# A change to a kernel

A Trainium2 kernel in raw Bass for eight cores. Each change is traced through the code before it is run; then its result is given, and at the end why.

## The inputs

From the reference program:

~~~python
kernel_name = 'mk_adj_resnorm_d1_adj_r2_81babd'
_drawn_inputs = setup_inputs
def setup_inputs(seed: int=0):
    np.random.seed(seed)
    _w = jnp.asarray
    def _rec_inputs():
        import jax
        import jax.numpy as jnp
        _gk = jax.random.key(seed)
        x = -0.000929 + 1 * jax.random.normal(jax.random.fold_in(_gk, 1), (2048, 256), jnp.float32)
        _w = (1.0 + jnp.arange(2048, dtype=jnp.float32)) ** (-0.5)
        _w = _w / _w.mean()
        _pij = jnp.clip(0.0078125 * _w[:, None] * _w[None, :], 0.0, 1.0)
        _a = jax.random.uniform(jax.random.fold_in(_gk, 2), (2048, 2048)) < _pij
        _af = _a.astype(jnp.float32)
        _af = _af * jax.random.uniform(jax.random.fold_in(_gk, 3), (2048, 2048), jnp.float32, 0.05, 5.22011)
        adj = _af
        return (x, adj)
    x, adj = _rec_inputs()
    def _L0_gnn_setup():
        import jax, jax.numpy as jnp
        import numpy as np
        N = 1024
        HID = 256
        H = 8
        key = jax.random.key(seed)
        ks = jax.random.split(key, 8)
        x = jax.random.normal(ks[0], (N, HID), dtype=jnp.float32)
        sp = jax.random.normal(ks[1], (N, N), dtype=jnp.float32)
        zero_mask = jax.random.uniform(ks[2], (N, N)) < 0.2
        spatial_encoding = jnp.where(zero_mask, 0.0, sp)
        edge_encoding = jax.random.normal(ks[3], (N, N), dtype=jnp.float32)
        s = 1.0 / np.sqrt(HID)
        Wq = jax.random.normal(ks[4], (HID, HID * H), dtype=jnp.float32) * s
        Wk = jax.random.normal(ks[5], (HID, HID * H), dtype=jnp.float32) * s
        Wv = jax.random.normal(ks[6], (HID, HID * H), dtype=jnp.float32) * s
        Wout = jax.random.normal(ks[7], (HID * H, HID), dtype=jnp.float32) * (1.0 / np.sqrt(HID * H))
        return {'x': x, 'spatial_encoding': spatial_encoding, 'edge_encoding': edge_encoding, 'Wq': Wq, 'Wk': Wk, 'Wv': Wv, 'Wout': Wout}
    _L0_gnn_all = _L0_gnn_setup()
    _L0_gnn_in = {k: v for k, v in _L0_gnn_all.items() if k in ('Wq', 'Wk', 'Wv', 'Wout')}
    del _L0_gnn_all
    return {'x': x, 'adj': adj, 'L0_gnn_Wq': _L0_gnn_in['Wq'], 'L0_gnn_Wk': _L0_gnn_in['Wk'], 'L0_gnn_Wv': _L0_gnn_in['Wv'], 'L0_gnn_Wout': _L0_gnn_in['Wout']}
def setup_inputs(seed=0):
    import zlib
    import numpy as np
    out = dict(_drawn_inputs(seed))
    spreads = {}
    factors = {}
    for name, (base, spread) in spreads.items():
        noise = np.random.default_rng([zlib.crc32(name.encode()), seed]).standard_normal(out[name].shape)
        drawn = base * np.exp(spread * noise) if base else spread * noise
        out[name] = jnp.asarray(drawn.astype(out[name].dtype))
    for name, factor in factors.items():
        out[name] = (out[name] * factor).astype(out[name].dtype)
    return out
~~~

## The kernel

This version passes the check below. Parts that the changes do not touch are left out, as marked.

~~~python
from contextlib import ExitStack
import concourse.bass as bass
from concourse import mybir
F32 = mybir.dt.float32
F32R = mybir.dt.float32r
ALU = mybir.AluOpType
ACT = mybir.ActivationFunctionType
AX = mybir.AxisListType
CORES = 8
P = 128
BANK = 512
MASKED = -1000000.0
EPS = 1e-5
def build_program(n, d, H):
    nc = bass.Bass("TRN2", target_bir_lowering=False, dynamic_dma_scratch_size=8192)
    R = n // H
    T = d // P
    ST = R // P
    CP = H // 2
    PAIRS = H // 2
    ITEMS = PAIRS * CP
    WIDE = ST * 2 * R
    HALF_SCALE = 0.5 * float(d) ** -0.5
    assert T == 2 and ST == 2 and 2 * R == BANK and 2 * d == BANK and H == CORES and CP == 4
# ... lines 25 to 31 left out
    wout = dram("wout", [H, P, T, d])
    x_first = dram("x_first", [T, P, 2 * R])
    x_t = dram("x_t", [PAIRS - 1, P, T * 2 * R])
    x_n = dram("x_n", [PAIRS, P, 2 * ST * d])
    adj_t = dram("adj_t", [CP, P, ST * 2 * R])
    x_res = dram("x_res", [P, ST, d])
    out = dram("out", [P, ST, d], "ExternalOutput")
    ctx = ExitStack()
    def sb(name, shape, dt=F32):
        return ctx.enter_context(nc.sbuf_tensor(name, shape, dt))
# ... lines 42 to 47 stand in the diff
    qk_hi, qk_lo = sb("qk_hi", [P, 2, 2, 2, R], F32R), sb("qk_lo", [P, 2, 2, 2, R], F32R)
    z_hi, z_lo = sb("z_hi", [P, 2, 2, 2, R], F32R), sb("z_lo", [P, 2, 2, 2, R], F32R)
    logits = [sb(f"logits{u}", [P, WIDE]) for u in range(LOGITS)]
    p_hi = [sb(f"p_hi{h}", [P, ST, BANK], F32R) for h in range(2)]
    p_lo = [sb(f"p_lo{h}", [P, ST, BANK], F32R) for h in range(2)]
    xa_hi, xa_lo = sb("xa_hi", [P, WIDE], F32R), sb("xa_lo", [P, WIDE], F32R)
    xb_hi, xb_lo = sb("xb_hi", [P, WIDE], F32R), sb("xb_lo", [P, WIDE], F32R)
# ... lines 55 to 66 stand in the diff
    eps, std, rstd = sb("eps", [P, 1]), sb("std", [P, ST]), sb("rstd", [P, ST])
    table_warm = sb("table_warm", [P, 2])
    wq_raw, wq_hi, wq_lo = wo_raw, wo_hi, wo_lo
    wk_raw = [raw[:, :].rearrange("p (k t e) -> p k t e", k=2, t=T) for raw in logits[LOGITS - CP:]]
# ... lines 71 to 77 stand in the diff
    wq_in, wk_in = [sem(f"wq_in{e}") for e in range(T)], [sem(f"wk_in{piece}") for piece in range(CP + 2)]
    adj_in, wv_in = [sem(f"adj_in{c}") for c in range(CP)], [sem(f"wv_in{c}") for c in range(CP)]
    first_xt_in = [sem(f"first_xt_in{e}") for e in range(T)]
    xt_in, xn_in, wo_in, res_in = sem("xt_in"), sem("xn_in"), sem("wo_in"), sem("res_in")
    const_steps = sem("const_steps")
    wq_hi_ready, wq_lo_ready = sem("wq_hi_ready"), sem("wq_lo_ready")
    wk_hi_ready, wk_lo_ready = sem("wk_hi_ready"), sem("wk_lo_ready")
    filled, evicted = sem("filled"), sem("evicted")
    mk_hi_ready, q_hi_ready, z_hi_ready = sem("mk_hi_ready"), sem("q_hi_ready"), sem("z_hi_ready")
    second_filled, block_hi_ready, second_lo_ready = sem("second_filled"), sem("block_hi_ready"), sem("second_lo_ready")
    first_xt_hi, first_xt_lo = sem("first_xt_hi"), sem("first_xt_lo")
    wv_hi_ready, wv_lo_ready = sem("wv_hi_ready"), sem("wv_lo_ready")
    xt_hi_ready, xt_lo_ready = sem("xt_hi_ready"), sem("xt_lo_ready")
# ... lines 91 to 108 stand in the diff
    stored = sem("stored")
    Z_LAG, O_LAG = CP, CP + 1
    LAST = PAIRS - 1
    BY_DVE = ITEMS - CP
    BY_POOL_TILES = 2 * BY_DVE
    STEPS = 2 * CP
# ... lines 115 to 164 left out
    def tile_no(i, h):
        return 2 * i + h
    def logits_of(i, h):
        return logits[tile_no(i, h) % LOGITS]
    def sums_after(i):
        p, c = divmod(i, CP)
        return p * (2 * CP - 1) + 2 * c + 1
# ... lines 172 to 177 stand in the diff
        return ps[:, 2 * s + h, 0:d]
    def last_y_no(s, h):
        return 2 * LAST + 2 * s + h
    block = ctx.enter_context(nc.Block())
    @block.sync
    def _(sp):
        def load_first_xt(e):
            half = slice(e * BANK, (e + 1) * BANK)
# ... lines 186 to 199 left out
        def load_wk(piece):
# ... lines 201 to 203 left out
            elif c == 0:
# ... lines 205 to 229 left out
        for p in range(1, PAIRS):
# ... lines 231 to 238 left out
            else:
                load_xn(p)
                for h in range(2 * p - 2, H):
# ... lines 242 to 247 left out
    def _(pe):
# ... lines 249 to 251 left out
        def warm_up():
            pe.wait_ge(const_steps, 2)
            for _ in range(WARM_UPS):
                pe.matmul(ps_m[:, 0:P], ident[:, :], ident[:, :], start=True, stop=True)
            pe.wait_ge(wk_in[0], 16)
            for _ in range(WARM_UPS // 4):
                pe.matmul(ps_m[:, 0:P], ident[:, :], ident[:, :], start=True, stop=True)
# ... lines 259 to 328 left out
        def s_product(i, h, s, a, b, e, **kw):
            p = i // CP
            return pe.matmul(half_of(fill("s", i, h), s), xt_cut(p, a)[:, e, h * R + s * P:h * R + (s + 1) * P],
# ... lines 332 to 354 left out
        def stage_z_high(i, h):
# ... lines 356 to 359 left out
            pe.wait_ge(p_hi_ready, tile_no(i, h) + 1)
# ... lines 361 to 366 left out
        def stage_z_low(i, h):
            pe.wait_ge(p_lo_ready, tile_no(i, h) + 1)
# ... lines 369 to 379 left out
        def stage_o_high(i, k):
# ... lines 381 to 383 left out
            elif c == k == 0:
# ... lines 385 to 408 left out
            for k in range(2):
                for e in range(T):
                    done = o_product(i, k, t, 0, 1, e, start=False, stop=k == 1 and e == T - 1)
            done.then_inc(o_ps, 1)
# ... lines 413 to 456 stand in the diff
        def stage_y(p, h):
            pe.wait_ge(o_lo_ready, p + 1)
            pe.wait_ge(wo_lo_ready, 2 * p + h + 1)
            for s in range(ST):
# ... lines 461 to 467 left out
        def stage_last_y():
            pe.wait_ge(wo_lo_ready, H)
# ... lines 470 to 499 left out
        stage_q(1, 0)
        stage_m(3)
        stage_s(0, 0)
        stage_q(1, 1)
# ... lines 504 to 511 stand in the diff
        transpose_keymax(0, 0)
        stage_s(CP, 0)
        spread_maxes(0, 0)
        stage_s(CP, 1)
        transpose_keymax(0, 1)
        stage_q_high(CP + 1, 0)
        spread_maxes(0, 1)
# ... lines 519 to 524 left out
        stage_s(CP + 1, 1)
        stage_o(0, 1)
        stage_z(1, 0)
        stage_z(1, 1)
# ... lines 529 to 539 stand in the diff
            if c == 0:
                stage_y(p - 2, 0)
            stage_s(g, 1)
# ... lines 543 to 561 stand in the diff
        stage_z_low(i, 1)
        stage_s_high(g, 1)
        spread_maxes(LAST, 0)
        stage_s_low(g, 1)
# ... lines 566 to 569 left out
        spread_maxes(LAST, 1)
        stage_z_low(BY_DVE, 0)
        stage_y(LAST - 1, 0)
        stage_y(LAST - 1, 1)
        stage_z(BY_DVE, 1)
        for i in range(BY_DVE + 1, ITEMS):
            for j in range(2):
# ... lines 577 to 583 stand in the diff
    def _(act):
        def cut_wq(e):
            act.wait_ge(wq_in[e], 16)
            act.activation(wq_hi[:, e, :], wq_raw[:, e, :], ACT.Copy).then_inc(wq_hi_ready, 1)
        def cut_wk(piece):
# ... lines 589 to 593 left out
            act.activation(wk_hi[c % 2][:, blocks, es], wk_raw[c][:, blocks, es], ACT.Copy).then_inc(wk_hi_ready, 1)
        def cut_first_m(k):
# ... lines 596 to 600 left out
            act.activation(m_hi[:, 0, :, cols], first_m(k)[:, :, cols], ACT.Copy,
                           scale=HALF_SCALE).then_inc(block_hi_ready, 1)
        def cut_m(c):
            act.wait_ge(filled, fill("m", c) + 1)
            for half, banks in parts_of(fill("m", c)):
                done = act.activation(m_hi[:, c, half, :], ps[:, banks, :], ACT.Copy, scale=HALF_SCALE)
            done.then_inc(mk_hi_ready, 1)
        def cut_wv(c):
            act.wait_ge(wv_in[c], 16)
            act.activation(wv_hi[:, c, :, :].rearrange("p t e -> p (t e)"), wv_raw[c][:, :],
                           ACT.Copy).then_inc(wv_hi_ready, 1)
        def cut_first_xt(e):
            half = slice(e * BANK, (e + 1) * BANK)
            act.wait_ge(first_xt_in[e], 16)
            act.activation(xa_hi[:, half], staging[:, half], ACT.Copy).then_inc(first_xt_hi, 1)
        def cut_xt(p):
# ... lines 617 to 619 left out
            act.activation(xt_of(p)[0][:, :], staging[:, :], ACT.Copy).then_inc(xt_hi_ready, 1)
        def cut_xn(p):
# ... lines 622 to 626 left out
            act.activation(xa_hi[:, :], staging[:, :], ACT.Copy).then_inc(xn_hi_ready, 1)
        def cut_wo(p, h):
# ... lines 629 to 631 left out
            elif h == 0:
                act.wait_ge(y_ps, 2 * p - 1)
            elif p == LAST:
# ... lines 635 to 639 left out
            act.activation(wo_cut(p, h, 0), wo_raw[:, :, :], ACT.Copy).then_inc(wo_hi_ready, 1)
        def cut_q(i, k):
            f = fill("q", i, k)
            act.wait_ge(filled, f + 1)
            if i >= 2:
                before = {2: 0, 3: 1, 4: 2, 5: 4}.get(i, i - 1)
                act.wait_ge(filled, fill("s", before, 1) + 1)
            for half, banks in parts_of(f):
# ... lines 648 to 667 stand in the diff
            else:
                act.wait_ge(last_shifted, tile_no(i, h) - BY_POOL_TILES + 1)
            if i:
                act.wait_ge(filled, fill("z", i - 1, h) + 1)
            act.activation(p_hi[h][:, :, :].rearrange("p s e -> p (s e)"), logits_of(i, h)[:, :], ACT.Exp,
                           scale=2.0).then_inc(p_hi_ready, 1)
        def exps(i, h):
            act.wait_ge(p_hi_ready, tile_no(i, h) + 1)
            act.activation(logits_of(i, h)[:, :], logits_of(i, h)[:, :], ACT.Exp, scale=2.0).then_inc(exp_ready, 1)
        def cut_z(i, h):
# ... lines 678 to 681 left out
            elif 0 < i <= BY_DVE:
                act.wait_ge(o_ps, 2 * i)
            for half, banks in parts_of(f):
                done = act.activation(z_of(i)[0][:, half, :, h, :],
                                      ps[:, banks, :].rearrange("p t (k r) -> p t k r", k=2), ACT.Copy)
            done.then_inc(z_hi_ready, 1)
        def cut_o(p):
# ... lines 689 to 691 left out
            act.activation(o_cut(p, 0).rearrange("p t h r -> p t (h r)"), ps_o[:, :, :],
                           ACT.Copy).then_inc(o_hi_ready, 1)
        def cut_last_o(t):
            act.wait_ge(o_ps, 2 * (ITEMS - 1) + t + 1)
            act.activation(o_cut(LAST, 0)[:, t, :, :].rearrange("p h r -> p (h r)"), ps_o[:, t, :],
                           ACT.Copy).then_inc(o_hi_ready, 1)
        for e in range(T):
# ... lines 699 to 705 stand in the diff
        cut_wq(1)
        cut_wk(2)
        cut_first_m(0)
        for e in range(T):
# ... lines 710 to 723 left out
        for r in range(2, CP + 1):
            cut_q(r, 0)
            if r < CP:
                cut_wv(2 * (r - 2))
# ... lines 728 to 738 stand in the diff
        cut_q(CP + 1, 1)
        cut_z(0, 0)
        cut_z(0, 1)
        high_p(1, 0)
        exps(1, 0)
        high_p(1, 1)
        exps(1, 1)
        cut_z(1, 0)
# ... lines 747 to 758 stand in the diff
                high_p(i, 1)
                exps(i, 1)
                cut_q(g, 1)
                cut_o(p - 2)
                cut_wo(p - 2, 1)
            else:
# ... lines 765 to 767 left out
                exps(i, 0)
                cut_q(g, 0)
                high_p(i, 1)
                exps(i, 1)
# ... lines 772 to 778 stand in the diff
        high_p(i, 0)
        exps(i, 0)
        cut_q(g, 0)
# ... lines 782 to 788 stand in the diff
        high_p(BY_DVE, 0)
        exps(BY_DVE, 0)
        cut_o(LAST - 1)
# ... lines 792 to 801 left out
            if i == BY_DVE + 1:
                cut_wo(LAST, 0)
            cut_z(i, 0)
# ... lines 805 to 811 stand in the diff
        for s in range(ST):
            act.wait_ge(moments_ready, s + 1)
            act.activation(std[:, s:s + 1], moments[:, s, 1:2], ACT.Sqrt, bias=eps[:, :]).then_inc(std_ready, 1)
    @block.gpsimd
    def _(pool):
        def cut_xt(p):
            pool.wait_ge(xt_hi_ready, p)
            if p > 1:
                pool.wait_ge(max_steps[1], maxes_after(p * CP - 1))
            pool.tensor_tensor(xt_of(p)[1][:, :], staging[:, :], xt_of(p)[0][:, :],
                               ALU.subtract).then_inc(xt_lo_ready, 1)
        def cut_xn(p):
            pool.wait_ge(xn_hi_ready, p + 1)
            pool.tensor_tensor(xa_lo[:, :], staging[:, :], xa_hi[:, :], ALU.subtract).then_inc(xn_lo_ready, 1)
        def cut_wo(p, h):
            pool.wait_ge(wo_hi_ready, 2 * p + h + 1)
            pool.tensor_tensor(wo_cut(p, h, 1), wo_raw[:, :, :], wo_cut(p, h, 0),
                               ALU.subtract).then_inc(wo_lo_ready, 1)
        def cut_wv(c):
            pool.wait_ge(max_steps[c % 2], maxes_after(1 + c // 2))
            pool.wait_ge(masks_joined, 2 * CP - 1)
            pool.wait_ge(bias_ready, c + 1)
            pool.wait_ge(wv_hi_ready, c + 1)
            pool.tensor_tensor(wv_lo[:, c, :, :].rearrange("p t e -> p (t e)"), wv_raw[c][:, :],
                               wv_hi[:, c, :, :].rearrange("p t e -> p (t e)"),
                               ALU.subtract).then_inc(wv_lo_ready, 1)
        def make_mask(c):
            pool.wait_ge(adj_in[c], 16)
            pool.tensor_scalar(masks[c], bias[:, c, :], 0.0, None, ALU.is_equal).then_inc(mask_ready, 1)
# ... lines 841 to 861 stand in the diff
            total, prob = p_sum[h], logits_of(i, h)
            if i >= BY_DVE:
                pool.wait_ge(p_lo_ready, tile_no(i, h) + 1)
# ... lines 865 to 877 stand in the diff
                           pattern=[[-1, P]], channel_multiplier=1).then_inc(const_steps, 1)
        pool.memset(eps[:, :], EPS)
        pool.memset(ones[:, :], 1.0).then_inc(const_steps, 1)
# ... lines 881 to 891 left out
        pool.wait_ge(shifted, 2)
        sum_probs(0, 0)
# ... lines 894 to 896 left out
        sum_probs(0, 1)
        sum_probs(1, 0)
        sum_probs(1, 1)
        for g in range(CP + 2, ITEMS):
# ... lines 901 to 906 left out
            sum_probs(i, 0)
            if c == 0:
                cut_xn(p - 1)
            sum_probs(i, 1)
# ... lines 911 to 915 left out
        sum_probs(BY_DVE, 0)
        cut_wo(LAST - 1, 1)
        sum_probs(BY_DVE, 1)
        for i in range(BY_DVE + 1, ITEMS):
            sum_probs(i, 0)
            if i < ITEMS - 1:
                sum_probs(i, 1)
# ... lines 923 to 926 left out
    def _(dve):
        def cut_wq(e):
            dve.wait_ge(wq_hi_ready, e + 1)
            dve.tensor_tensor(wq_lo[:, e, :], wq_raw[:, e, :], wq_hi[:, e, :], ALU.subtract).then_inc(wq_lo_ready, 1)
        def cut_wk(piece):
            c, blocks, es = wk_pieces[piece]
            dve.wait_ge(wk_hi_ready, piece + 1)
            dve.tensor_tensor(wk_lo[c % 2][:, blocks, es], wk_raw[c][:, blocks, es], wk_hi[c % 2][:, blocks, es],
                              ALU.subtract).then_inc(wk_lo_ready, 1)
        def cut_first_m(k):
            cols = slice(k * d, (k + 1) * d)
            dve.wait_ge(block_hi_ready, k + 1)
            dve.scalar_tensor_tensor(m_lo[:, 0, :, cols], first_m(k)[:, :, cols], HALF_SCALE, m_hi[:, 0, :, cols],
                                     ALU.mult, ALU.subtract).then_inc(second_lo_ready if k else evicted, 1)
        def cut_first_xt(e):
            half = slice(e * BANK, (e + 1) * BANK)
            dve.wait_ge(first_xt_hi, e + 1)
            dve.tensor_tensor(xa_lo[:, half], staging[:, half], xa_hi[:, half], ALU.subtract).then_inc(first_xt_lo, 1)
        def cut_m(c):
            dve.wait_ge(mk_hi_ready, c)
            for half, banks in parts_of(fill("m", c)):
                done = dve.scalar_tensor_tensor(m_lo[:, c, half, :], ps[:, banks, :], HALF_SCALE, m_hi[:, c, half, :],
                                                ALU.mult, ALU.subtract)
            done.then_inc(evicted, 1)
        def make_bias(c):
            dve.wait_ge(mask_ready, c + 1)
# ... lines 953 to 961 stand in the diff
                hi, lo = (cut[:, :, half, k, :].rearrange("p h t r -> p t h r") for cut in qk_of(i))
                done = dve.tensor_tensor(lo, ps[:, banks, :].rearrange("p t (h r) -> p t h r", h=2), hi, ALU.subtract)
            done.then_inc(evicted, 1)
        def add_bias(i, h):
# ... lines 966 to 969 left out
            old = tile_no(i, h) - LOGITS
            if old >= 0:
                dve.wait_ge(summed[h], sums_after(old // 2))
                dve.wait_ge(p_lo_ready, old + 1)
            elif old >= -CP:
                dve.wait_ge(wv_lo_ready, old + CP + 1)
            new, offset = (raw.rearrange("p (s q) -> p s q", s=ST) for raw in (logits_of(i, h)[:, :], bias[:, c, :]))
            for half, banks in parts_of(f):
                done = dve.tensor_tensor(new[:, half, :], ps[:, banks, :], offset[:, half, :], ALU.add)
            done.then_inc(evicted, 1)
        def join_maxes(i, h):
            p, c = divmod(i, CP)
# ... lines 982 to 1009 stand in the diff
            tile = logits_of(i, h)[:, :].rearrange("p (k q) -> p k q", q=R)
            dve.tensor_tensor(tile, tile, ps_m[:, h * R:(h + 1) * R].unsqueeze(1).to_broadcast([P, WIDE // R, R]),
                              ALU.subtract).then_inc(last_shifted, 1)
        def cut_p(i, h):
            dve.wait_ge(exp_ready, tile_no(i, h) + 1)
            dve.tensor_tensor(p_lo[h][:, :, :].rearrange("p s e -> p (s e)"), logits_of(i, h)[:, :],
                              p_hi[h][:, :, :].rearrange("p s e -> p (s e)"),
                              ALU.subtract).then_inc(p_lo_ready, 1)
        def cut_z(i, h):
            dve.wait_ge(z_hi_ready, 2 * i + h + 1)
            for half, banks in parts_of(fill("z", i, h)):
                hi, lo = (cut[:, half, :, h, :] for cut in z_of(i))
                done = dve.tensor_tensor(lo, ps[:, banks, :].rearrange("p t (k r) -> p t k r", k=2), hi, ALU.subtract)
            done.then_inc(evicted, 1)
        def cut_o(p):
            dve.wait_ge(o_hi_ready, p + 1)
            hi, lo = (o_cut(p, part).rearrange("p t h r -> p t (h r)") for part in range(2))
            dve.tensor_tensor(lo, ps_o[:, :, :], hi, ALU.subtract).then_inc(o_lo_ready, 1)
        def cut_last_o(t):
            dve.wait_ge(o_hi_ready, LAST + t + 1)
            hi, lo = (o_cut(LAST, part)[:, t, :, :].rearrange("p h r -> p (h r)") for part in range(2))
            dve.tensor_tensor(lo, ps_o[:, t, :], hi, ALU.subtract).then_inc(o_lo_ready, 1)
        def sum_probs(i, h):
# ... lines 1033 to 1061 stand in the diff
            if p:
                dve.wait_ge(y_added, 2 * ST * p)
            dve.tensor_tensor(weight[:, :, :], rdenom[:, :, :], keep[:, :].unsqueeze(1).to_broadcast([P, 2, ST]),
                              ALU.mult).then_inc(weight_ready, 1)
        def add_head(p, h):
            for s in range(ST):
# ... lines 1068 to 1072 left out
                dve.wait_ge(weight_ready, p + 1)
                dve.scalar_tensor_tensor(acc[:, s, :], ps_o[:, h, s * d:(s + 1) * d], weight[:, h, s:s + 1],
                                         acc[:, s, :], ALU.mult, ALU.add).then_inc(y_added, 1)
        def add_last(s, h):
            dve.wait_ge(y_ps, last_y_no(s, h) + 1)
            dve.wait_ge(weight_ready, LAST + 1)
            dve.wait_ge(y_added, 2 * ST * LAST + (2 * s + 1 if h else 0))
            dve.scalar_tensor_tensor(acc[:, s, :], y_last(s, h), weight[:, h, s:s + 1],
                                     acc[:, s, :], ALU.mult, ALU.add).then_inc(y_added, 1)
# ... lines 1082 to 1090 left out
        def scale_rows(s):
            dve.wait_ge(rstd_ready, s + 1)
            dve.tensor_scalar(acc[:, s, :], acc[:, s, :], moments[:, s, 0:1], rstd[:, s:s + 1],
                              ALU.subtract, ALU.mult).then_inc(normed, 1)
# ... lines 1095 to 1130 left out
        add_bias(0, 1)
        make_bias(3)
        join_maxes(0, 1)
        for r in range(2, CP + 1):
# ... lines 1135 to 1142 stand in the diff
                reduce_maxes(0, 0)
            join_maxes(r - 1, 1)
        add_bias(CP, 0)
        reduce_maxes(0, 1)
# ... lines 1147 to 1160 left out
        add_bias(CP + 1, 1)
        join_maxes(CP + 1, 1)
        cut_z(1, 0)
        for g in range(CP + 2, ITEMS - 1):
# ... lines 1165 to 1177 stand in the diff
            cut_p(i, 0)
            if c == 0:
                cut_o(p - 2)
            cut_p(i, 1)
# ... lines 1182 to 1187 left out
                join_maxes(g, 1)
            else:
                add_bias(g, 1)
                add_head(p - 2, 0)
# ... lines 1192 to 1221 stand in the diff
        add_head(LAST - 1, 0)
        cut_p(BY_DVE, 1)
        cut_z(BY_DVE, 0)
        add_head(LAST - 1, 1)
# ... lines 1226 to 1229 left out
            if i + 1 < ITEMS:
                shift(i + 1, 0)
            cut_p(i, 1)
            cut_z(i, 0)
# ... lines 1234 to 1244 stand in the diff
    return nc
def kernel(x, adj, L0_gnn_Wq, L0_gnn_Wk, L0_gnn_Wv, L0_gnn_Wout):
    import numpy as np
    from concourse.bass_utils import run_bass_kernel_spmd
    x, adj, wq, wk, wv, wout = (np.asarray(a) for a in (x, adj, L0_gnn_Wq, L0_gnn_Wk, L0_gnn_Wv, L0_gnn_Wout))
    n, d = x.shape
    H = wq.shape[1] // d
    R, T, CP, ST, PAIRS = n // H, d // P, H // 2, n // H // P, H // 2
    lay = np.ascontiguousarray
    wk_t = wk.reshape(d, CP, 2, T, P).transpose(1, 4, 2, 3, 0)
    x_t = x.reshape(PAIRS, 2, R, T, P).transpose(0, 4, 3, 1, 2).reshape(PAIRS, P, T, 2 * R)
    shared = {
# ... lines 1257 to 1260 left out
        "wout": lay(wout.reshape(H, T, P, d).transpose(0, 2, 1, 3)),
        "x_first": lay(x_t[0].transpose(1, 0, 2)),
        "x_t": lay(x_t[1:].reshape(PAIRS - 1, P, T * 2 * R)),
# ... lines 1264 to 1266 left out
    for b in range(CORES):
        rows = adj[b::H]
        in_maps.append(dict(
            shared,
            wq_t=lay(wq[:, b * d:(b + 1) * d].reshape(d, T, P).transpose(1, 2, 0)),
            adj_t=lay(rows.reshape(R, ST, P, CP, 2).transpose(3, 2, 1, 4, 0).reshape(CP, P, ST * 2 * R)),
            x_res=lay(x[b::H].reshape(ST, P, d).transpose(1, 0, 2)),
        ))
    nc = build_program(n, d, H)
    r = run_bass_kernel_spmd(nc, in_maps, core_ids=list(range(CORES)))
    outs = [r.results[b]["out"].transpose(1, 0, 2).reshape(R, d) for b in range(CORES)]
    return lay(np.stack(outs, axis=1).reshape(n, d))
~~~

## The check

Each version is built for the chip and then run in the instruction-level simulator with its race detector on. The run must end, and the outputs must be finite and agree with the reference within bounds. A version can fail by a data race, a semaphore race, a deadlock, NaN or inf, wrong values, a read of memory that it has not written, or a refusal by the build. The simulator fills memory that was never written with NaN and refuses most reads of bytes that still belong to an earlier tile.

## Change 1, to the kernel above

~~~diff
--- before.py
+++ after.py
@@ -42,6 +42,7 @@
     def sem(name):
         return ctx.enter_context(nc.semaphore(name))
     LOGITS = 10
+    SQ, QUADS = 32, P // 32
     m_hi, m_lo = sb("m_hi", [P, CP, T, BANK], F32R), sb("m_lo", [P, CP, T, BANK], F32R)
     wv_hi, wv_lo = sb("wv_hi", [P, CP, T, BANK], F32R), sb("wv_lo", [P, CP, T, BANK], F32R)
     bias = sb("bias", [P, CP, WIDE])
@@ -55,12 +56,14 @@
     staging, wo_raw = sb("staging", [P, WIDE]), sb("wo_raw", [P, T, d])
     wo_hi, wo_lo = sb("wo_hi", [P, T, d], F32R), sb("wo_lo", [P, T, d], F32R)
     acc = sb("acc", [P, ST, d])
-    keymax = [sb(f"keymax{h}", [P, BANK]) for h in range(2)]
-    maxes = [sb(f"maxes{h}", [P, R]) for h in range(2)]
-    rowmax = sb("rowmax", [P, 2, ST])
-    p_sum = [sb(f"p_sum{h}", [P, BANK]) for h in range(2)]
-    den_hi, den_lo, ones_r = sb("den_hi", [P, 2, R], F32R), sb("den_lo", [P, 2, R], F32R), sb("ones_r", [P, P], F32R)
-    den_diag, denom = sb("den_diag", [P, 2 * ST, P]), sb("denom", [P, 2 * ST])
+    keymax_of, p_sum_of = sb("keymax", [P, 2, BANK]), sb("p_sum", [P, 2, BANK])
+    keymax, p_sum = ([both[:, h, :] for h in range(2)] for both in (keymax_of, p_sum_of))
+    maxes, rowmax = sb("maxes", [P, 2, R]), sb("rowmax", [P, 2, ST])
+    denom, all_masked = sb("denom", [P, 2 * ST]), sb("all_masked", [P, BANK])
+    squares, by_quadrant = sb("squares", [P, 2, R]), sb("by_quadrant", [P, QUADS, 2 * R // SQ])
+    query_max, query_sum, query_masked = (sb("query_max", [P, 2 * R // SQ]), sb("query_sum", [P, 2 * R // SQ]),
+                                          sb("query_masked", [P, R // SQ]))
+    rows_masked = sb("rows_masked", [P, ST])
     ident, ones = sb("ident", [P, P]), sb("ones", [P, P])
     keep, rdenom, weight = sb("keep", [P, ST]), sb("rdenom", [P, 2, ST]), sb("weight", [P, 2, ST])
     stats, moments = sb("stats", [P, ST, 6]), sb("moments", [P, ST, 2])
@@ -71,7 +74,6 @@
     wv_raw = logits[LOGITS - CP:]
     wk_hi, wk_lo = ([cut[:, :, :].rearrange("p k (t e) -> p k t e", t=T) for cut in cuts] for cuts in (p_hi, p_lo))
     masks = [wv_lo[:, c, :, :].rearrange("p t e -> p (t e)") for c in range(CP)]
-    all_masked = den_hi[:, :, :].rearrange("p h r -> p (h r)")
     ps = ctx.enter_context(nc.psum_tensor("ps_ring", [P, 5, BANK], F32))
     ps_m = ctx.enter_context(nc.psum_tensor("ps_misc", [P, BANK], F32))
     ps_o = ctx.enter_context(nc.psum_tensor("ps_o", [P, 2, BANK], F32))
@@ -91,18 +93,22 @@
     xn_hi_ready, xn_lo_ready = sem("xn_hi_ready"), sem("xn_lo_ready")
     wo_hi_ready, wo_lo_ready = sem("wo_hi_ready"), sem("wo_lo_ready")
     mask_ready, bias_ready, masks_joined = sem("mask_ready"), sem("bias_ready"), sem("masks_joined")
-    keep_ps, keep_ready = sem("keep_ps"), sem("keep_ready")
+    keep_ready = sem("keep_ready")
     max_steps = [sem(f"max_steps{h}") for h in range(2)]
     keymax_ps, rowmax_ready, maxes_ps, maxes_ready = (
         sem("keymax_ps"), sem("rowmax_ready"), sem("maxes_ps"), sem("maxes_ready"))
+    max_turned, max_squares, max_gathered, max_spread = (
+        sem("max_turned"), sem("max_squares"), sem("max_gathered"), sem("max_spread"))
+    sum_turned, sum_squares, sum_gathered, query_sums = (
+        sem("sum_turned"), sem("sum_squares"), sem("sum_gathered"), sem("query_sums"))
+    masked_folded, masked_turned, masked_squares, masked_gathered, masked_steps = (
+        sem("masked_folded"), sem("masked_turned"), sem("masked_squares"), sem("masked_gathered"), sem("masked_steps"))
     shifted, last_shifted, exp_ready = sem("shifted"), sem("last_shifted"), sem("exp_ready")
     summed = [sem(f"summed{h}") for h in range(2)]
     p_hi_ready, p_lo_ready = sem("p_hi_ready"), sem("p_lo_ready")
     o_ps, o_hi_ready, o_lo_ready = sem("o_ps"), sem("o_hi_ready"), sem("o_lo_ready")
-    sums_joined, den_hi_ready, den_lo_ready = sem("sums_joined"), sem("den_hi_ready"), sem("den_lo_ready")
-    diag_ready, denom_ready = sem("diag_ready"), sem("denom_ready")
-    ones_ready, denom_ps, rdenom_ready, weight_ready = (
-        sem("ones_ready"), sem("denom_ps"), sem("rdenom_ready"), sem("weight_ready"))
+    sums_joined, denom_ready, rdenom_ready, weight_ready = (
+        sem("sums_joined"), sem("denom_ready"), sem("rdenom_ready"), sem("weight_ready"))
     y_ps, y_added = sem("y_ps"), sem("y_added")
     stats_ready, moments_ready, std_ready, rstd_ready, normed = (
         sem("stats_ready"), sem("moments_ready"), sem("std_ready"), sem("rstd_ready"), sem("normed"))
@@ -172,6 +178,12 @@
     def maxes_after(i):
         p, c = divmod(i, CP)
         return p * STEPS + 2 * c + (2 if c == CP - 1 else 1)
+    def by_pe(p):
+        return p in (0, LAST)
+    def maxes_made(p, h):
+        return p + 2 if p else h + 1
+    def reduced(p, h):
+        return h + 1 if p == 0 else 2 + h + 1
     def first_m(k):
         return ps_o[:, :, :] if k else ps[:, bank_of(0, 0):bank_of(0, 1) + 1, :]
     def y_last(s, h):
@@ -413,44 +425,23 @@
         def transpose_keymax(p, h):
             pe.wait_ge(max_steps[h], (p + 1) * STEPS)
             if h:
-                pe.wait_ge(rowmax_ready, 2 * p + 1)
+                pe.wait_ge(rowmax_ready, reduced(p, 0))
                 if p == 0:
                     pe.wait_ge(maxes_ready, 1)
-                elif p == LAST:
+                else:
                     pe.wait_ge(last_shifted, 1)
             elif p:
-                pe.wait_ge(maxes_ready, 2 * p)
-                if p > 1:
-                    pe.wait_ge(diag_ready, p if p == LAST else p - 1)
-            else:
-                pe.wait_ge(keep_ready, 1)
+                pe.wait_ge(maxes_ready, 2)
             for s in range(ST):
                 done = pe.transpose(ps_m[:, h * R + s * P:h * R + (s + 1) * P], keymax[h][:, s * P:(s + 1) * P],
                                     ident[:, :])
             done.then_inc(keymax_ps, 1)
         def spread_maxes(p, h):
-            pe.wait_ge(rowmax_ready, 2 * p + h + 1)
+            pe.wait_ge(rowmax_ready, reduced(p, h))
             for s in range(ST):
                 done = pe.transpose(ps_m[:, h * R + s * P:h * R + (s + 1) * P],
                                     rowmax[:, h, s:s + 1].to_broadcast([P, P]), ident[:, :])
             done.then_inc(maxes_ps, 1)
-        def count_masked():
-            pe.wait_ge(masks_joined, 2 * CP - 1)
-            pe.wait_ge(ones_ready, 1)
-            for s in range(ST):
-                for k in range(2):
-                    done = pe.matmul(ps_m[:, 2 * s:2 * s + 2], all_masked[:, k * R + s * P:k * R + (s + 1) * P],
-                                     ones_r[:, 0:2], start=k == 0, stop=k == 1)
-            done.then_inc(keep_ps, 1)
-        def sum_probs(p):
-            pe.wait_ge(den_lo_ready, p + 1)
-            pe.wait_ge(maxes_ready, min(2 * p + 4, H - 2))
-            if p == LAST:
-                pe.wait_ge(last_shifted, 2 * CP)
-            for den in (den_hi, den_lo):
-                done = pe.matmul(ps_m[:, :], ones_r[:, :], den[:, :, :].rearrange("p h r -> p (h r)"),
-                                 start=den is den_hi, stop=den is den_lo)
-            done.then_inc(denom_ps, 1)
         def y_product(p, h, y, s, e, a, b, **kw):
             return pe.matmul(y, o_cut(p, a)[:, e, h, s * P:(s + 1) * P], wo_cut(p, h, b)[:, e, :],
                              skip_group_check=True, **kw)
@@ -504,8 +495,6 @@
         stage_s(0, 1)
         for r in range(2, CP + 1):
             stage_q(r, 0)
-            if r == CP:
-                count_masked()
             stage_s(r - 1, 0)
             stage_q(r, 1)
             stage_s(r - 1, 1)
@@ -529,11 +518,7 @@
         for g in range(CP + 2, ITEMS - 1):
             p, c = divmod(g, CP)
             stage_q(g, 0)
-            if c == 0:
-                spread_maxes(p - 1, 1)
             stage_o(g - O_LAG, 0)
-            if c == 0:
-                sum_probs(p - 2)
             stage_q(g, 1)
             stage_o(g - O_LAG, 1)
             stage_s(g, 0)
@@ -543,19 +528,13 @@
             if c == 0:
                 stage_y(p - 2, 1)
             stage_z(g - Z_LAG, 0)
-            if c == CP - 1:
-                transpose_keymax(p, 0)
             stage_z(g - Z_LAG, 1)
-            if c == CP - 1:
-                transpose_keymax(p, 1)
-                spread_maxes(p, 0)
         g, i = ITEMS - 1, BY_DVE - 1
         stage_q(g, 0)
         stage_o(i - 1, 0)
         stage_q(g, 1)
         stage_o(i - 1, 1)
         stage_s(g, 0)
-        sum_probs(LAST - 1)
         stage_z(i, 0)
         stage_z_high(i, 1)
         transpose_keymax(LAST, 0)
@@ -577,7 +556,6 @@
                 stage_z(i, j)
                 stage_o(i - 1, j)
         stage_last_o(0)
-        sum_probs(LAST)
         stage_last_o(1)
         stage_last_y()
     @block.scalar
@@ -648,20 +626,9 @@
                 done = act.activation(qk_of(i)[0][:, :, half, k, :].rearrange("p h t r -> p t h r"),
                                       ps[:, banks, :].rearrange("p t (h r) -> p t h r", h=2), ACT.Copy)
             done.then_inc(q_hi_ready, 1)
-        def copy_maxes(p, h):
-            act.wait_ge(maxes_ps, 2 * p + h + 1)
-            if p:
-                act.wait_ge(shifted, tile_no(p * CP - 1, h) + 1)
-            act.activation(maxes[h][:, :], ps_m[:, h * R:(h + 1) * R], ACT.Copy).then_inc(maxes_ready, 1)
-        def cut_sums(p):
-            act.wait_ge(sums_joined, 2 * (p + 1))
-            if p:
-                act.wait_ge(denom_ps, p)
-            else:
-                act.wait_ge(keep_ps, 1)
-            for h in range(2):
-                done = act.activation(den_hi[:, h, :], p_sum[h][:, 0:R], ACT.Copy)
-            done.then_inc(den_hi_ready, 1)
+        def copy_maxes(h):
+            act.wait_ge(maxes_ps, h + 1)
+            act.activation(maxes[:, h, :], ps_m[:, h * R:(h + 1) * R], ACT.Copy).then_inc(maxes_ready, 1)
         def high_p(i, h):
             if tile_no(i, h) < BY_POOL_TILES:
                 act.wait_ge(shifted, tile_no(i, h) + 1)
@@ -699,7 +666,6 @@
             act.dma_start(wq_raw[:, e, :], wq_t[e]).then_inc(wq_in[e], 16)
         act.wait_ge(const_steps, 3)
         act.activation(table_warm[:, :], ones[:, 0:2], ACT.Exp)
-        act.activation(ones_r[:, :], ones[:, :], ACT.Copy).then_inc(ones_ready, 1)
         cut_wk(0)
         cut_wq(0)
         cut_wk(1)
@@ -728,11 +694,11 @@
             cut_q(r, 1)
             if r < CP:
                 cut_wv(2 * (r - 2) + 1)
-        copy_maxes(0, 0)
+        copy_maxes(0)
         cut_xn(0)
         high_p(0, 0)
         exps(0, 0)
-        copy_maxes(0, 1)
+        copy_maxes(1)
         cut_q(CP + 1, 0)
         high_p(0, 1)
         exps(0, 1)
@@ -747,12 +713,9 @@
         for g in range(CP + 2, ITEMS - 1):
             p, c = divmod(g, CP)
             i = g - Z_LAG
-            if c == 0:
-                copy_maxes(p - 1, 0)
             cut_z(i - 1, 1)
             if c == 0:
                 cut_q(g, 0)
-                copy_maxes(p - 1, 1)
                 high_p(i, 0)
                 exps(i, 0)
                 cut_xn(p - 1)
@@ -772,7 +735,6 @@
                 cut_q(g, 1)
             if c == CP - 1:
                 cut_xt(p + 1)
-                cut_sums(p - 1)
             cut_z(i, 0)
         g, i = ITEMS - 1, BY_DVE - 1
         cut_z(i - 1, 1)
@@ -782,7 +744,6 @@
         high_p(i, 1)
         exps(i, 1)
         cut_q(g, 1)
-        cut_sums(LAST - 1)
         cut_z(i, 0)
         cut_xn(LAST)
         cut_z(i, 1)
@@ -805,7 +766,6 @@
         act.wait_ge(const_steps, 3)
         act.activation(table_warm[:, :], ones[:, 0:2], ACT.Sqrt)
         cut_z(ITEMS - 1, 1)
-        cut_sums(LAST)
         cut_wo(LAST, 1)
         for t in range(T):
             cut_last_o(t)
@@ -841,21 +801,21 @@
         def join_masks(c):
             pool.wait_ge(mask_ready, c + 1)
             if c == 0:
-                pool.tensor_tensor(all_masked, masks[c][:, 0:BANK], masks[c][:, BANK:WIDE],
+                pool.tensor_tensor(all_masked[:, :], masks[c][:, 0:BANK], masks[c][:, BANK:WIDE],
                                    ALU.mult).then_inc(masks_joined, 1)
             else:
                 for s in range(ST):
                     pool.wait_ge(masks_joined, 2 * c - 1 + s)
-                    pool.tensor_tensor(all_masked, all_masked, masks[c][:, s * BANK:(s + 1) * BANK],
+                    pool.tensor_tensor(all_masked[:, :], all_masked[:, :], masks[c][:, s * BANK:(s + 1) * BANK],
                                        ALU.mult).then_inc(masks_joined, 1)
         def shift(i, h):
-            pool.wait_ge(maxes_ready, 2 * (i // CP) + h + 1)
+            pool.wait_ge(maxes_ready, maxes_made(i // CP, h))
             if i == 1:
                 pool.wait_ge(shifted, 2)
             if h == 0 and i > 1 and i % CP:
                 pool.wait_ge(max_steps[1], maxes_after(i + Z_LAG - 1))
             tile = logits_of(i, h)[:, :].rearrange("p (k q) -> p k q", q=R)
-            pool.tensor_tensor(tile, tile, maxes[h][:, :].unsqueeze(1).to_broadcast([P, WIDE // R, R]),
+            pool.tensor_tensor(tile, tile, maxes[:, h, :].unsqueeze(1).to_broadcast([P, WIDE // R, R]),
                                ALU.subtract).then_inc(shifted, 1)
         def sum_probs(i, h):
             p, c = divmod(i, CP)
@@ -865,13 +825,13 @@
             pool.wait_ge(exp_ready, tile_no(i, h) + 1)
             if c == 0:
                 if p:
-                    pool.wait_ge(den_lo_ready, p)
-                pool.tensor_tensor(total[:, :], prob[:, 0:BANK], prob[:, BANK:WIDE], ALU.add).then_inc(summed[h], 1)
+                    pool.wait_ge(sum_turned, p)
+                pool.tensor_tensor(total, prob[:, 0:BANK], prob[:, BANK:WIDE], ALU.add).then_inc(summed[h], 1)
             else:
                 pool.wait_ge(summed[h], sums_after(i - 1))
-                pool.tensor_tensor(total[:, :], total[:, :], prob[:, 0:BANK], ALU.add).then_inc(summed[h], 1)
+                pool.tensor_tensor(total, total, prob[:, 0:BANK], ALU.add).then_inc(summed[h], 1)
                 pool.wait_ge(summed[h], sums_after(i) - 1)
-                pool.tensor_tensor(total[:, :], total[:, :], prob[:, BANK:WIDE], ALU.add).then_inc(summed[h], 1)
+                pool.tensor_tensor(total, total, prob[:, BANK:WIDE], ALU.add).then_inc(summed[h], 1)
         pool.memset(ident[:, :], 0.0).then_inc(const_steps, 1)
         pool.wait_ge(const_steps, 1)
         pool.affine_select(out=ident[:, :], in_=ident[:, :], compare_op=ALU.not_equal, fill=1.0, base=0,
@@ -953,9 +913,30 @@
             dve.scalar_tensor_tensor(bias[:, c, :], masks[c], 0.5 * MASKED, bias[:, c, :],
                                      ALU.mult, ALU.add).then_inc(bias_ready, 1)
         def make_keep():
-            dve.wait_ge(keep_ps, 1)
-            dve.tensor_scalar(keep[:, :], ps_m[:, 0:2 * ST].rearrange("p (s o) -> p s o", o=2)[:, :, 0],
-                              2 * P - 0.5, None, ALU.is_lt).then_inc(keep_ready, 1)
+            dve.wait_ge(masks_joined, 2 * CP - 1)
+            dve.tensor_tensor(all_masked[:, 0:R], all_masked[:, 0:R], all_masked[:, R:BANK],
+                              ALU.mult).then_inc(masked_folded, 1)
+            dve.wait_ge(masked_folded, 1)
+            dve.wait_ge(max_squares, 1)
+            dve.transpose(squares[:, 0, :], all_masked[:, 0:R]).then_inc(masked_turned, 1)
+            dve.wait_ge(masked_turned, 1)
+            dve.wait_ge(max_spread, 1)
+            dve.tensor_reduce(by_quadrant[:, 0, 0:R // SQ], squares[:, 0, :].rearrange("p (b k) -> p b k", k=SQ), AX.X,
+                              ALU.min).then_inc(masked_squares, 1)
+            dve.wait_ge(masked_squares, 1)
+            for a in range(1, QUADS):
+                dve.tensor_copy(by_quadrant[0:SQ, a, 0:R // SQ],
+                                by_quadrant[a * SQ:(a + 1) * SQ, 0, 0:R // SQ]).then_inc(masked_gathered, 1)
+            dve.wait_ge(masked_gathered, QUADS - 1)
+            dve.tensor_reduce(query_masked[0:SQ, :], by_quadrant[0:SQ, :, 0:R // SQ].rearrange("p a b -> p b a"), AX.X,
+                              ALU.min).then_inc(masked_steps, 1)
+            dve.wait_ge(masked_steps, 1)
+            for a in range(QUADS):
+                dve.tensor_copy(rows_masked[a * SQ:(a + 1) * SQ, :],
+                                query_masked[0:SQ, :].rearrange("p (s a) -> p a s", a=QUADS)[:, a, :]
+                                ).then_inc(masked_steps, 1)
+            dve.wait_ge(masked_steps, QUADS + 1)
+            dve.tensor_scalar(keep[:, :], rows_masked[:, :], 0.5, None, ALU.is_lt).then_inc(keep_ready, 1)
         def cut_q(i, k):
             dve.wait_ge(q_hi_ready, 2 * i + k + 1)
             for half, banks in parts_of(fill("q", i, k)):
@@ -982,28 +963,54 @@
             new, key = logits_of(i, h), keymax[h]
             dve.wait_ge(evicted, fill("s", i, h) + 1)
             if c == 0:
-                if p:
-                    dve.wait_ge(keymax_ps, 2 * (p - 1) + h + 1)
-                dve.tensor_tensor(key[:, :], new[:, 0:BANK], new[:, BANK:WIDE], ALU.max).then_inc(max_steps[h], 1)
+                if p and by_pe(p - 1):
+                    dve.wait_ge(keymax_ps, h + 1)
+                elif p:
+                    dve.wait_ge(max_turned, p - 1)
+                dve.tensor_tensor(key, new[:, 0:BANK], new[:, BANK:WIDE], ALU.max).then_inc(max_steps[h], 1)
             else:
                 for s in range(ST):
                     dve.wait_ge(max_steps[h], p * STEPS + 2 * c - 1 + s)
-                    dve.tensor_tensor(key[:, :], key[:, :], new[:, s * BANK:(s + 1) * BANK],
+                    dve.tensor_tensor(key, key, new[:, s * BANK:(s + 1) * BANK],
                                       ALU.max).then_inc(max_steps[h], 1)
             if c == CP - 1:
                 dve.wait_ge(max_steps[h], (p + 1) * STEPS - 1)
                 dve.tensor_tensor(key[:, 0:R], key[:, 0:R], key[:, R:BANK], ALU.max).then_inc(max_steps[h], 1)
         def reduce_maxes(p, h):
-            dve.wait_ge(keymax_ps, 2 * p + h + 1)
+            dve.wait_ge(keymax_ps, reduced(p, h))
             if h and p < LAST:
-                dve.wait_ge(maxes_ready, 2 * p + 1)
+                dve.wait_ge(maxes_ready, 1)
             dve.tensor_reduce(rowmax[:, h, :], ps_m[:, h * R:(h + 1) * R].rearrange("p (s k) -> p s k", s=ST), AX.X,
                               ALU.max).then_inc(rowmax_ready, 1)
+        def spread_maxes(p):
+            for h in range(2):
+                dve.wait_ge(max_steps[h], (p + 1) * STEPS)
+            if p > 1:
+                dve.wait_ge(sum_squares, p - 1)
+            dve.transpose(squares[:, :, :], keymax_of[:, :, 0:R]).then_inc(max_turned, 1)
+            dve.wait_ge(max_turned, p)
+            if p > 1:
+                dve.wait_ge(query_sums, (QUADS + 1) * (p - 1))
+            dve.tensor_reduce(by_quadrant[:, 0, :], squares[:, :, :].rearrange("p h (b k) -> p (h b) k", k=SQ), AX.X,
+                              ALU.max).then_inc(max_squares, 1)
+            dve.wait_ge(max_squares, p)
+            for a in range(1, QUADS):
+                dve.tensor_copy(by_quadrant[0:SQ, a, :], by_quadrant[a * SQ:(a + 1) * SQ, 0, :]).then_inc(max_gathered, 1)
+            dve.wait_ge(max_gathered, (QUADS - 1) * p)
+            dve.tensor_reduce(query_max[0:SQ, :], by_quadrant[0:SQ, :, :].rearrange("p a n -> p n a"), AX.X,
+                              ALU.max).then_inc(max_spread, 1)
+            dve.wait_ge(max_spread, QUADS * (p - 1) + 1)
+            for a in range(1, QUADS):
+                dve.tensor_copy(query_max[a * SQ:(a + 1) * SQ, :], query_max[0:SQ, :]).then_inc(max_spread, 1)
+            dve.wait_ge(max_spread, QUADS * p)
+            dve.wait_ge(shifted, 2 * CP * p)
+            dve.transpose(maxes[:, :, :].rearrange("p h (b k) -> p (h b) k", k=SQ),
+                          query_max[:, :].unsqueeze(2).to_broadcast([P, 2 * R // SQ, SQ])).then_inc(maxes_ready, 1)
         def shift_second():
             dve.wait_ge(maxes_ready, 2)
             dve.wait_ge(shifted, 1)
             tile = logits_of(0, 1)[:, :].rearrange("p (k q) -> p k q", q=R)
-            dve.tensor_tensor(tile, tile, maxes[1][:, :].unsqueeze(1).to_broadcast([P, WIDE // R, R]),
+            dve.tensor_tensor(tile, tile, maxes[:, 1, :].unsqueeze(1).to_broadcast([P, WIDE // R, R]),
                               ALU.subtract).then_inc(shifted, 1)
         def shift(i, h):
             dve.wait_ge(maxes_ps, 2 * LAST + (1 if tile_no(i, h) == BY_POOL_TILES else 2))
@@ -1033,29 +1040,42 @@
             total, prob = p_sum[h], logits_of(i, h)
             dve.wait_ge(exp_ready, tile_no(i, h) + 1)
             dve.wait_ge(summed[h], sums_after(i - 1))
-            dve.tensor_tensor(total[:, :], total[:, :], prob[:, 0:BANK], ALU.add).then_inc(summed[h], 1)
+            dve.tensor_tensor(total, total, prob[:, 0:BANK], ALU.add).then_inc(summed[h], 1)
             dve.wait_ge(summed[h], sums_after(i) - 1)
-            dve.tensor_tensor(total[:, :], total[:, :], prob[:, BANK:WIDE], ALU.add).then_inc(summed[h], 1)
+            dve.tensor_tensor(total, total, prob[:, BANK:WIDE], ALU.add).then_inc(summed[h], 1)
         def join_sums(p):
             for h in range(2):
                 total = p_sum[h]
                 dve.wait_ge(summed[h], sums_after(CP * p + CP - 1))
                 dve.tensor_tensor(total[:, 0:R], total[:, 0:R], total[:, R:BANK], ALU.add).then_inc(sums_joined, 1)
-        def cut_sums(p):
-            dve.wait_ge(den_hi_ready, p + 1)
-            for h in range(2):
-                done = dve.tensor_tensor(den_lo[:, h, :], p_sum[h][:, 0:R], den_hi[:, h, :], ALU.subtract)
-            done.then_inc(den_lo_ready, 1)
-        def pick_sums(p):
-            dve.wait_ge(denom_ps, p + 1)
+        def invert_sums(p):
+            dve.wait_ge(sums_joined, 2 * (p + 1))
+            dve.wait_ge(max_squares, min(p + 1, LAST - 1))
+            if p < LAST - 1:
+                dve.wait_ge(max_spread, QUADS * (p + 1))
+            if p == 0:
+                dve.wait_ge(keep_ready, 1)
+            else:
+                dve.wait_ge(sum_squares, p)
+            dve.transpose(squares[:, :, :], p_sum_of[:, :, 0:R]).then_inc(sum_turned, 1)
+            dve.wait_ge(sum_turned, p + 1)
+            if p:
+                dve.wait_ge(query_sums, (QUADS + 1) * p)
+            dve.tensor_reduce(by_quadrant[:, 0, :], squares[:, :, :].rearrange("p h (b k) -> p (h b) k", k=SQ), AX.X,
+                              ALU.add).then_inc(sum_squares, 1)
+            dve.wait_ge(sum_squares, p + 1)
+            for a in range(1, QUADS):
+                dve.tensor_copy(by_quadrant[0:SQ, a, :], by_quadrant[a * SQ:(a + 1) * SQ, 0, :]).then_inc(sum_gathered, 1)
+            dve.wait_ge(sum_gathered, (QUADS - 1) * (p + 1))
+            dve.tensor_reduce(query_sum[0:SQ, :], by_quadrant[0:SQ, :, :].rearrange("p a n -> p n a"), AX.X,
+                              ALU.add).then_inc(query_sums, 1)
+            dve.wait_ge(query_sums, (QUADS + 1) * p + 1)
             if p:
                 dve.wait_ge(rdenom_ready, p)
-            dve.tensor_tensor(den_diag[:, :, :], ps_m[:, :].rearrange("p (s q) -> p s q", q=P),
-                              ident[:, :].unsqueeze(1).to_broadcast([P, 2 * ST, P]), ALU.mult).then_inc(diag_ready, 1)
-        def invert_sums(p):
-            dve.wait_ge(diag_ready, p + 1)
-            dve.tensor_reduce(denom[:, :], den_diag[:, :, :], AX.X, ALU.add).then_inc(denom_ready, 1)
-            dve.wait_ge(denom_ready, p + 1)
+            for a in range(QUADS):
+                dve.tensor_copy(denom[a * SQ:(a + 1) * SQ, :],
+                                query_sum[0:SQ, :].rearrange("p (n a) -> p a n", a=QUADS)[:, a, :]).then_inc(query_sums, 1)
+            dve.wait_ge(query_sums, (QUADS + 1) * (p + 1))
             dve.reciprocal(rdenom[:, :, :].rearrange("p h s -> p (h s)"), denom[:, :]).then_inc(rdenom_ready, 1)
         def make_weights(p):
             dve.wait_ge(rdenom_ready, p + 1)
@@ -1135,8 +1155,6 @@
             cut_q(r, 0)
             add_bias(r - 1, 0)
             join_maxes(r - 1, 0)
-            if r == CP:
-                make_keep()
             cut_q(r, 1)
             add_bias(r - 1, 1)
             if r == CP:
@@ -1165,13 +1183,12 @@
             p, c = divmod(g, CP)
             i = g - Z_LAG
             if c == 0:
-                reduce_maxes(p - 1, 1)
+                spread_maxes(p - 1)
+                if p == 2:
+                    make_keep()
             cut_z(i - 1, 1)
-            if c == 0:
-                cut_sums(p - 2)
             cut_q(g, 0)
             if c == 0:
-                pick_sums(p - 2)
                 invert_sums(p - 2)
                 make_weights(p - 2)
             cut_q(g, 1)
@@ -1192,30 +1209,26 @@
                 join_maxes(g, 0)
                 add_head(p - 2, 1)
                 join_maxes(g, 1)
-            if c == CP - 1:
-                reduce_maxes(p, 0)
             cut_z(i, 0)
         g, i = ITEMS - 1, BY_DVE - 1
         cut_z(i - 1, 1)
         cut_q(g, 0)
         join_sums(LAST - 1)
         cut_q(g, 1)
-        cut_sums(LAST - 1)
         cut_p(i, 0)
         cut_p(i, 1)
         add_bias(g, 0)
-        pick_sums(LAST - 1)
         join_maxes(g, 0)
         cut_z(i, 0)
         reduce_maxes(LAST, 0)
+        invert_sums(LAST - 1)
+        make_weights(LAST - 1)
         cut_z(i, 1)
         shift(BY_DVE, 0)
         add_bias(g, 1)
         join_maxes(g, 1)
         cut_p(BY_DVE, 0)
         reduce_maxes(LAST, 1)
-        invert_sums(LAST - 1)
-        make_weights(LAST - 1)
         cut_o(LAST - 1)
         shift(BY_DVE, 1)
         shift(BY_DVE + 1, 0)
@@ -1234,11 +1247,9 @@
         sum_probs(ITEMS - 1, 1)
         join_sums(LAST)
         cut_z(ITEMS - 1, 1)
-        cut_sums(LAST)
-        cut_last_o(0)
-        pick_sums(LAST)
         invert_sums(LAST)
         make_weights(LAST)
+        cut_last_o(0)
         cut_last_o(1)
         normalise()
     ctx.close()
~~~

### Trace

1. Hunks in order.
 - Constants: `SQ, QUADS = 32, 4`.
 - Buffers: keymax, p_sum and maxes become joint tensors. den_hi, den_lo, ones_r and den_diag go. all_masked, squares, by_quadrant, query_max, query_sum, query_masked and rows_masked arrive.
 - Semaphores: keep_ps, den_hi_ready, den_lo_ready, diag_ready, ones_ready and denom_ps go. The max_*, sum_* and masked_* families and query_sums arrive.
 - Helpers: by_pe, maxes_made, reduced.
 - PE: transpose_keymax and spread_maxes are rethresholded; count_masked, sum_probs and their calls go; the in-loop calls of transpose_keymax and spread_maxes go.
 - ACT: copy_maxes takes only h; cut_sums and ones_r go.
 - Pool: join_masks, shift and sum_probs use the new buffers and thresholds.
 - DVE: make_keep, join_maxes, reduce_maxes, new spread_maxes, invert_sums, and their calls.
 Sizes: R=256, CP=4, PAIRS=4, LAST=3, ITEMS=16, BY_DVE=12, BY_POOL_TILES=24, STEPS=8.

2. Space per partition. Removed: den_hi and den_lo 4096 B, ones_r 512 B, den_diag 2048 B. Added: all_masked 2048 B, squares 2048 B, by_quadrant 256 B and a few small tiles. The total falls, so space closes.

3. Does the block transpose compute the right maximum? `dve.transpose(squares[:, :, :], keymax_of[:, :, 0:R])` works on 32×32 blocks, which is what the Trainium skill's Vector engine page states. squares[32a+k, h, 32b+q] = keymax[32a+q, h, 32b+k]. The reduction over the last 32 gives by_quadrant[32a+k, 0, 8h+b], the maximum over quadrant a's keys for query 32b+k. Three copies bring quadrants 1 to 3 to partitions 0 to 31, and the next reduction joins four. query_max is copied to all quadrants, and the broadcast transpose yields maxes[any, h, 32b+q] = query_max[q, 8h+b]. The arithmetic closes.

4. make_keep. Pool ends with masks_joined = 1+2·3 = 7, which is the wait. The fold, the transpose, a min and the gather follow, each after its wait. rows_masked takes block b = 4s+a to partition 32a+k, column s, which is query 128s+32a+k. Then `ALU.is_lt` 0.5 keeps rows that are not all masked. masked_steps reaches 1+4 = 5 = QUADS+1. Values close.

5. Reuse of squares and by_quadrant. The order at g=8 is spread_maxes(1), make_keep, invert_sums(0); at g=12 it is spread_maxes(2), invert_sums(1). spread_maxes(2) waits sum_squares 1 before writing squares and query_sums 5 before by_quadrant. invert_sums(1) waits max_squares 2, max_spread 8 and sum_squares 1. invert_sums(2) waits max_squares min(3,2) = 2 and sum_squares 2. All counts can be met by earlier work.

6. Can query_max be overwritten at p=2 while the p=1 transpose reads it? DVE has waited by then for exp_ready of tiles 8 and up in `cut_p`. Those exps follow ACT's wait on shifted, which follows Pool's wait on maxes_ready 3, the p=1 transpose's increment. Ordered.

7. maxes_ready counts: ACT gives 1 and 2, DVE gives 3 (p=1) and 4 (p=2). maxes_made gives 1, 2 for p=0, then 3 and 4. Pool shifts only tiles below 24, so p ≤ 2. The rewrite waits `shifted, 2 * CP * p`, that is 8 and 16, met by the tiles of the pair before. Closed.

8. keymax reuse. join_maxes at p=1 waits keymax_ps h+1, at p=2 max_turned 1, at p=3 max_turned 2. keymax_ps now gets 2 at p=0 and 2 at LAST. `reduced` asks 1, 2 and 3, 4, and rowmax_ready follows the same numbers. Those thresholds were renumbered to match.

9. Is maxes_ps renumbered as well? Its only increment in the printed code is in PE's spread_maxes: `done.then_inc(maxes_ps, 1)`. The old calls were (0,0), (0,1), then in the loop g = 6 to 14 `spread_maxes(p, 0)` at g=7 and 11 and `spread_maxes(p - 1, 1)` at g=8 and 12, then (LAST,0), (LAST,1). That is 8 in all. The loop calls are removed, leaving 2 + 2 = 4. DVE's new function of the same name increments max_turned, max_squares, max_gathered, max_spread and maxes_ready, never maxes_ps.

10. Who waits on maxes_ps? ACT's `act.wait_ge(maxes_ps, h + 1)` asks 1 and 2, which is met. DVE's `shift` is a context line left as it was: `dve.wait_ge(maxes_ps, 2 * LAST + (1 if tile_no(i, h) == BY_POOL_TILES else 2))`. For shift(12, 0), tile_no = 24 = BY_POOL_TILES, so it asks 7. The other tiles ask 8. The old count gave exactly 7 after (LAST,0) and 8 after (LAST,1); the new count gives 3 and 4.

11. Could a left-out line supply four increments? The old thresholds are met exactly by the eight printed old calls, and left-out lines are not changed by the diff. An additional four there would have made the old waits pass too early. Nothing printed supplies them.

12. What happens at that point? DVE reaches `shift(BY_DVE, 0)` after invert_sums(LAST-1) and cut_z(11, 1), and waits for 7. PE's transpose_keymax(LAST, 1) waits `last_shifted, 1`, which only `shift` increments, so spread_maxes(LAST, 1) never issues and the count stays at 3. ACT's high_p(12, 0) also waits last_shifted. All queues stop. No data ordering can release it.

13. Remaining places. At g=8 Pool's first sum of pair 1 waits sum_turned 1 from invert_sums(0), whose own waits are on completed work: sums_joined 2 (its loop call is in left-out lines), keep_ready 1, max_squares 1 and max_spread 4. No cycle there. The 32-partition copies shift whole quadrants, with one SBUF input each, so the skill's two-input hang rule does not apply. Whether the builder takes a 3-D or broadcast transpose operand, the Trainium skill does not say.

14. Weighing: the quadrant arithmetic, buffer reuse and other renumbered semaphores hold. The unrenumbered maxes_ps threshold is unsatisfiable on every schedule: 3 of 7. A refusal of the transpose operands would come earlier but nothing shown supports it. The forecast is a hang at DVE's first last-pair shift.

Verdict before the run: it deadlocks (chance of passing: 3 in 100).

### Result

The version deadlocked.

~~~text
DeadlockException: Deadlock detected!
simulate(): machine quiescent with 5 timeline(s) still parked — deadlock:
  Core 0: DVE waits for PE, PE waits for DVE.
  Core 0: DVE is stuck at I-3855 (EventSemaphore, just before kernel.py:1018): maxes_ps (Sem153) is 3 and must be >= 7. PE I-2106 (Matmult, kernel.py:442) would add 1, but comes 19 instructions after I-2087, where PE is stuck. What has yet to be added would bring it only to 4.
  Core 0: PE is stuck at I-2087 (EventSemaphore, just before kernel.py:436): max_steps1 (Sem150) is 29 and must be >= 32. DVE I-3864 (TensorTensor, kernel.py:974) would add 1, but comes 9 instructions after I-3855, where DVE is stuck; 2 more instructions would add to it.
  Core 0: SP is stuck at I-93 (EventSemaphore, just before kernel.py:211): wo_lo_ready (Sem144) is 5 and must be >= 6. PL I-3120 (TensorTensor, kernel.py:788) would add 1, but comes 5 instructions after I-3115, where PL is stuck; 2 more instructions would add to it.
  Core 0: PL is stuck at I-3115 (EventSemaphore, just before kernel.py:829): p_lo_ready (Sem174) is 24 and must be >= 25. DVE I-3870 (TensorTensor, kernel.py:1022) would add 1, but comes 15 instructions after I-3855, where DVE is stuck; 7 more instructions would add to it.
  Core 0: ACT is stuck at I-2783 (EventSemaphore, just before kernel.py:639): last_shifted (Sem169) is 0 and must be >= 1. DVE I-3856 (TensorTensor, kernel.py:1018) would add 1, but comes 1 instruction after I-3855, where DVE is stuck; 7 more instructions would add to it.
~~~

## Trying a fix

Step 10 found it: DVE's `shift` asks `maxes_ps` for 7, where the message has 3 and an end total of 4. PE stands at an earlier wait of `transpose_keymax` than step 12 named, `max_steps1` 29 of 32. The thresholds must become 3 and 4.

~~~diff
--- before.py
+++ after.py
@@ -1014,5 +1014,5 @@
                               ALU.subtract).then_inc(shifted, 1)
         def shift(i, h):
-            dve.wait_ge(maxes_ps, 2 * LAST + (1 if tile_no(i, h) == BY_POOL_TILES else 2))
+            dve.wait_ge(maxes_ps, 2 + (1 if tile_no(i, h) == BY_POOL_TILES else 2))
             tile = logits_of(i, h)[:, :].rearrange("p (k q) -> p k q", q=R)
             dve.tensor_tensor(tile, tile, ps_m[:, h * R:(h + 1) * R].unsqueeze(1).to_broadcast([P, WIDE // R, R]),
~~~

Tile 24 then passes at 3, after `spread_maxes(LAST, 0)`, and raises `last_shifted`; DVE goes on to `join_maxes`, PE gets 32 and adds the fourth count, which the later tiles await. That count follows `last_shifted`, so it cannot race the wait for 3. No space is added. The tail was never run: `invert_sums(LAST)` asks for sums and counts made by then. A hidden race or wrong value there is the remaining risk, and looks small. Chance of passing: 88 in 100.

The patched version passed the check.

The run confirms that the waits for 3 and 4 can be met and that the last pair's shifts, sums and output finish without a reported race and within the bounds; the patched version was not run on a chip. The patch cures the fault. It adds no order, since each wait still names the same transpose as before the change, and gives up no part of the change. The printed code shows no other place to mend.

## Why change 1 failed

A wait for a count above everything that the program adds to the semaphore cannot end on any schedule. The rule rests on the code's own counts. Before the change PE's in-loop calls of `spread_maxes` supplied four of the six counts that `2 * LAST` took for granted. A chip would hang too: the Trainium skill's page on debugging hangs lists unsatisfiable semaphore waits as a cause.

The trace in hindsight. The forecast of a deadlock was right. Steps 9 and 10 decided it.

Step 12 names a wait that PE had not reached: "PE's transpose_keymax(LAST, 1) waits `last_shifted, 1`, which only `shift` increments, so spread_maxes(LAST, 1) never issues". The function first waits for `max_steps[h], (p + 1) * STEPS`, and PE stopped there, behind `join_maxes(g, 1)` on DVE's own parked queue.

The message settles step 11: no left-out line supplies the missing increments. The builds and the patched version's pass settle what step 13 left open, whether the transpose operands are accepted. Step 13 also leaned on a left-out `join_sums` call; the pass shows that its wait is met.

To carry over. When a change removes some of the instructions that increment a semaphore, recount its total and compare every remaining wait on it, including waits in functions the diff shows only as context and thresholds built from constants such as `2 * LAST`.
